# A change to a kernel

A Trainium2 kernel in raw Bass. Each change is traced through the code before it is run; then its result is given, and at the end why.

## The inputs

From the reference program:

~~~python
kernel_name = 'mk_macaron_d1_jaxref_r4_6ff480'
_drawn_inputs = setup_inputs
def setup_inputs(seed: int=0):
    np.random.seed(seed)
    _w = jnp.asarray
    def _L0_attn_setup():
        import jax, jax.numpy as jnp
        import numpy as np
        B, L, D_INNER, D_STATE, DT_RANK = (4, 256, 512, 16, 128)
        key = jax.random.key(seed)
        ks = jax.random.split(key, 4)
        x = jax.random.normal(ks[0], (B, L, D_INNER), dtype=jnp.float32)
        W_x = jax.random.normal(ks[1], (DT_RANK + 2 * D_STATE, D_INNER), dtype=jnp.float32) * 0.02
        W_dt = jax.random.uniform(ks[2], (D_INNER, DT_RANK), dtype=jnp.float32, minval=-0.1, maxval=0.1)
        b_dt = jax.random.normal(ks[3], (D_INNER,), dtype=jnp.float32) * 0.02
        A_log = jnp.log(jnp.tile(jnp.arange(1, D_STATE + 1, dtype=jnp.float32)[None, :], (D_INNER, 1)))
        D_param = jnp.ones((D_INNER,), dtype=jnp.float32)
        return {'x': x, 'W_x': W_x, 'W_dt': W_dt, 'b_dt': b_dt, 'A_log': A_log, 'D_param': D_param}
    _L0_attn_in = _L0_attn_setup()
    def _L0_ffn_setup():
        import jax, jax.numpy as jnp
        import numpy as np
        EPS = 1e-08
        def _quantize(w):
            gamma = jnp.mean(jnp.abs(w))
            return jnp.clip(jnp.round(w / (gamma + EPS)), -1.0, 1.0)
        def _bitlinear(x, w):
            return jnp.matmul(x, _quantize(w).T)
        key = jax.random.key(seed)
        k1, k2, k3, k4 = jax.random.split(key, 4)
        d, h = (512, 1408)
        x = jax.random.normal(k1, (4, 512, d), dtype=jnp.float32)
        w1 = jax.random.normal(k2, (h, d), dtype=jnp.float32)
        w2 = jax.random.normal(k3, (h, d), dtype=jnp.float32)
        w3 = jax.random.normal(k4, (d, h), dtype=jnp.float32)
        return {'x': x, 'w1': w1, 'w2': w2, 'w3': w3}
    _L0_ffn_in = _L0_ffn_setup()
    _d = {'L0_attn_x': _L0_attn_in['x'], 'L0_attn_W_x': _L0_attn_in['W_x'], 'L0_attn_W_dt': _L0_attn_in['W_dt'], 'L0_attn_b_dt': _L0_attn_in['b_dt'], 'L0_attn_A_log': _L0_attn_in['A_log'], 'L0_attn_D_param': _L0_attn_in['D_param'], 'L0_ffn_w1': _L0_ffn_in['w1'], 'L0_ffn_w2': _L0_ffn_in['w2'], 'L0_ffn_w3': _L0_ffn_in['w3']}
    _x0 = _d['L0_attn_x']
    _d['L0_attn_x'] = jax.random.normal(jax.random.fold_in(jax.random.key(seed), 1), (1, 2048, 512), dtype=_x0.dtype)
    del _x0
    return _d
def setup_inputs(seed=0):
    import zlib
    import numpy as np
    out = dict(_drawn_inputs(seed))
    spreads = {'L0_attn_D_param': (1.0, 0.6)}
    factors = {'L0_attn_W_x': 8.0, 'L0_attn_W_dt': 8.0, 'L0_attn_b_dt': 34.483, 'L0_attn_A_log': 8.0}
    for name, (base, spread) in spreads.items():
        noise = np.random.default_rng([zlib.crc32(name.encode()), seed]).standard_normal(out[name].shape)
        drawn = base * np.exp(spread * noise) if base else spread * noise
        out[name] = jnp.asarray(drawn.astype(out[name].dtype))
    for name, factor in factors.items():
        out[name] = (out[name] * factor).astype(out[name].dtype)
    return out
~~~

## The kernel

This version passes the check below. Parts that the changes do not touch are left out, as marked.

~~~python
from contextlib import ExitStack
import concourse.bass as bass
from concourse import mybir
F32 = mybir.dt.float32
F16 = mybir.dt.float16
BF16 = mybir.dt.bfloat16
ALU = mybir.AluOpType
ACT = mybir.ActivationFunctionType
P = 128
T, D, H = 2048, 512, 1408
NS, RANK = 16, 128
KD, KH = D // P, H // P
TC = 256
HR = 4
HID_RING = 8
NC = T // TC
BC = 2 * NS
BC3 = 3 * BC
LN_EPS, Q_EPS = 1e-5, 1e-8
X_SCALE = 32.0
HID_SCALE = 2 * X_SCALE
AT_PE = dict(
    up1=[0, 1, 1, 11, 11, 12, 13, 30, 30, 31, 32],
    down1=[43, 52],
    up2=[60, 60, 72, 73, 81, 83, 91, 100, 112, 112, 113],
    down2=[122, 133], mean2=11, var2=41, spread2=51, mean1=62, var1=82, spread1=93, xz=103, z0=113, z1=122,
    mean0=131, var0=142, spread0=152)
AT_ACT = dict(
    gate1=[1, 11, 11, 11, 12, 21, 21, 22, 31, 31, 32],
    hi1=[10, 12, 20, 21, 21, 30, 30, 30, 40, 40, 41],
    gate2=[61, 61, 71, 71, 81, 92, 92, 101, 111, 111, 111],
    hi2=[71, 71, 81, 90, 91, 101, 102, 110, 112, 120, 121], square2=21, std2=50, x_hi2=51, square1=71, std1=82,
    dt_raw=102, z0=111, z1=121, logs=122, square0=131, std0=140, x_hi0=150, d_xln=91, bc_mid=122)
AT_DVE = dict(
    hid1=[10, 21, 21, 22, 23, 30, 30, 32, 41, 41, 43],
    res1=[70, 70],
    hid2=[70, 80, 81, 82, 90, 103, 110, 110, 122, 122, 123],
    res2=[140, 151], centre2=22, recip2=53, norm2=60, centre1=73, recip1=92, norm1=93, centre0=133, recip0=143,
    norm0=150, bc_low=132)
AT_POOL = dict(
    lo1=[10, 11, 11, 21, 30, 30, 30, 40, 40, 40, 40],
    lo2=[70, 71, 81, 90, 101, 110, 120, 120, 121, 121, 121], fold_x2=1, fold_sq2=30, x_lo2=41, softplus=140,
    fold_x0=60, x_lo0=141, bc_rest=120, add_x1=91)
def due(times, now):
    return [n for n, t in enumerate(times) if t == now]
def macaron(nc, xT, w_xT, w_dtT, b_dt, a_log, d_param, w1T, w2T, w3T, outT):
    ctx = ExitStack()
    with ctx:
        ctx.enter_context(nc.allow_non_contiguous_dma(reason="small per-channel parameters"))
        def sb(name, shape, dt=F32):
            return ctx.enter_context(nc.sbuf_tensor(name, shape, dt))
        def pb(name, shape):
            return ctx.enter_context(nc.psum_tensor(name, shape, F32))
        def sem(name):
            return ctx.enter_context(nc.semaphore(name))
# ... lines 56 to 58 left out
        shared = sb("shared", [P, 3 * KD * H])
        w_raw = [shared[:, i * KD * H:(i + 1) * KD * H] for i in range(3)]
        taken = [0]
        def carve(n):
            at = taken[0]
            taken[0] += n * KD * TC
            assert taken[0] <= 3 * KD * H
            return shared[:, at:taken[0]].rearrange("p (n k t) -> p n k t", n=n, k=KD)
        states = carve(HR)
        dbx = carve(2)
        prod = carve(2)
        y = carve(1)
        dt = carve(2)
        u = carve(2)
        x1d = carve(2)
        sp_l = carve(1)[:, 0, :, :]
        last_state = sb("last_state", [P, NS, KD])
        wx = sb("wx", [P, KD, RANK])
        wbc = sb("wbc", [P, KD, BC3])
        wdt = sb("wdt", [P, D])
        a_neg = sb("a_neg", [P, KD, NS])
        bdt = sb("bdt", [P, KD])
        dpar = sb("dpar", [P, KD])
        mean_w = sb("mean_w", [P, P])
        ones = sb("ones", [P, P])
        ident = sb("ident", [P, P])
        sel = sb("sel", [BC3, BC], BF16)
# ... lines 86 to 100 left out
        tanh = sb("tanh", [P, 3, TC])
        hid = sb("hid", [P, HID_RING, TC])
        hid_hi = sb("hid_hi", [P, KH, TC], F16)
        hid_lo = sb("hid_lo", [P, KH, TC], F16)
        dt_raw = sb("dt_raw", [P, TC])
        bc_parts = sb("bc_parts", [BC3, 2, TC], BF16)
        bc_rest = sb("bc_rest", [BC3, TC])
        sp_e = sb("sp_e", [P, KD, TC])
        sp_t = sb("sp_t", [P, KD, TC])
        decay = [pb(f"decay{i}", [P, 2, TC]) for i in range(2)]
        bc_row = [pb(f"bc_row{i}", [P, 2, TC]) for i in range(2)]
        work = [pb(f"work{i}", [P, 2, TC]) for i in range(3)]
        stat = pb("stat", [P, 2, TC])
        gamma_bank = bc_row[0]
        ln0_bank, z1_bank, bc_bank = work[1], work[0], work[2]
        w_loaded = [[sem(f"w{m}_{q}_loaded") for q in range(KD)] for m in range(3)]
        params_loaded = sem("params_loaded")
        x_loaded = [sem("x_even_loaded"), sem("x_odd_loaded")]
        x2_free = [sem("x2_even_free"), sem("x2_odd_free")]
# ... lines 120 to 142 left out
        dt_raw_done, bc_step = sem("dt_raw_done"), sem("bc_step")
        z_done, z_read = sem("z_done"), sem("z_read")
        sp_plus1 = sem("sp_plus1")
        sp_exp, sp_w, sp_ln, sp_tail = sem("sp_exp"), sem("sp_w"), sem("sp_ln"), sem("sp_tail")
        u_done, d_xln_done, x1d_done = sem("u_done"), sem("d_xln_done"), sem("x1d_done")
        bc_done, decay_done = sem("bc_row_done"), sem("decay_done")
        dbx_done, scan_done = sem("dbx_done"), sem("scan_done")
        prod_done, y_done = sem("prod_done"), sem("y_done")
        state_saved = sem("state_saved")
        def ffn1_pass(chunk):
            return chunk if isinstance(chunk, int) and chunk < 2 else 2 * (chunk - 1)
        def ffn2_pass(chunk):
            return chunk + NC if isinstance(chunk, int) and chunk >= NC - 2 else 2 * chunk + 3
        def bank_of(which, item):
            return work[(which + item) % 3]
        def which_before(f, which):
            return which if isinstance(f, int) and f in (1, 2 * NC - 1) else 1 - which
        def hid_slot(which, h):
            return (h + which * HID_RING // 2) % HID_RING
        W1_CUT = 5
        W_CUTS = [0, 2, 5, 8, KH]
        W_DVE = [(0, 1), (0, 3)]
        DVE_QUARTERS = [sum(w <= m for w, _ in W_DVE) for m in range(3)]
        ACT_QUARTERS = [KD * (m + 1) - DVE_QUARTERS[m] for m in range(3)]
        def first(c):
            return isinstance(c, int) and c == 0
        def last(c):
            return isinstance(c, int) and c == NC - 1
        def before_last(c):
            return isinstance(c, int) and c == NC - 2
        def scan_all(engine, scan_chunk):
            scan_chunk(0, 0)
            with engine.Fori(0, (NC - 4) // 2) as i:
                for j in range(2):
                    scan_chunk(2 * i + 1 + j, (1 + j) % 2)
            for c in range(NC - 3, NC):
                scan_chunk(c, c % 2)
        def bcast(row):
            return row.unsqueeze(1).to_broadcast([P, KD, TC])
        def softplus_tail(waits, engine, c, par):
            waits.wait_ge(sp_w, c + 1)
            engine.tensor_tensor(sp_t[:, :, :], sp_e[:, :, :], sp_t[:, :, :], ALU.subtract).then_inc(sp_tail, 1)
            waits.wait_ge(sp_tail, 3 * c + 1)
            waits.wait_ge(sp_ln, c + 1)
            engine.tensor_tensor(sp_t[:, :, :], sp_l, sp_t[:, :, :], ALU.add).then_inc(sp_tail, 1)
            waits.wait_ge(sp_tail, 3 * c + 2)
            engine.tensor_tensor(dt[:, par, :, :], dt[:, par, :, :], sp_t[:, :, :], ALU.add).then_inc(sp_tail, 1)
            waits.wait_ge(sp_tail, 3 * c + 3)
            engine.tensor_tensor(u[:, par, :, :], dt[:, par, :, :], xln[:, :, :], ALU.mult).then_inc(u_done, 1)
        def fold(waits, engine, summed, count, dst, src):
            engine.tensor_tensor(dst[:, 0:2, :], src[:, 0:2, :], src[:, 2:4, :], ALU.add).then_inc(summed, 1)
            waits.wait_ge(summed, 2 * count - 1)
            engine.tensor_tensor(dst[:, 0, :], dst[:, 0, :], dst[:, 1, :], ALU.add).then_inc(summed, 1)
        def weights(m, lo, hi):
            if m < 2:
                return ((q1, q2)[m][:, :, lo * P:hi * P],
                        w_raw[m].rearrange("p (k h) -> p k h", k=KD)[:, :, lo * P:hi * P])
            return q3[:, lo:hi, :], w_raw[m].rearrange("p (h d) -> p h d", h=KH)[:, lo:hi, :]
        block = ctx.enter_context(nc.Block())
        @block.sync
        def _(sp):
# ... lines 204 to 207 left out
            def load_x(par, tok):
                nc.sync.dma_start(x_in[:, par, :, :], x_v[:, :, tok]).then_inc(x_loaded[par], 16)
# ... lines 210 to 225 left out
            nc.sync.dma_start(wdt[:, :], w_dtT).then_inc(params_loaded, 16)
            nc.sync.dma_start(a_neg[:, :, :], a_log.rearrange("(k p) n -> p k n", p=P)).then_inc(params_loaded, 16)
            nc.sync.dma_start(bdt[:, :], b_dt.rearrange("(k p) -> p k", p=P)).then_inc(params_loaded, 16)
            nc.sync.dma_start(dpar[:, :], d_param.rearrange("(k p) -> p k", p=P)).then_inc(params_loaded, 16)
            def tokens(c):
                return slice(c * TC, (c + 1) * TC) if isinstance(c, int) else bass.ds(c * TC, TC)
            def scan_chunk(c, par):
                if not last(c) and not before_last(c):
                    sp.wait_ge(down_read, 2 if first(c) else 4 * c)
                    load_x(par, tokens(c + 2))
                if not first(c):
                    sp.wait_ge(down_read, 2 * ffn2_pass(c - 1) + 2)
                    store(c - 1, 1 - par)
            def store(c, par):
                nc.sync.dma_start(out_v[:, :, tokens(c)], x2[:, par, :, :]).then_inc(x2_free[par], 16)
# ... lines 241 to 249 left out
            def mm(out, lhsT, rhs, start, stop):
                return nc.tensor.matmul(out, lhsT, rhs, start=start, stop=stop)
# ... lines 252 to 268 left out
            def ln_spread_of(i, count, bank=stat):
                pe.wait_ge(ln_rstd[i], count)
                for j in range(TC // P):
                    ins = mm(bank[:, 1, j * P:(j + 1) * P], rstd[i][:, j:j + 1].to_broadcast([P, P]), ident[:, :], True, True)
                ins.then_inc(ln_spread[i], 1)
# ... lines 274 to 313 left out
            def project_bc(c, bank):
                for k in range(KD):
                    ins = mm(bank[0:BC3, 1, :], wbc[:, k, :], xln[:, k, :], k == 0, k == KD - 1)
                ins.then_inc(bc_mm, 1)
# ... lines 318 to 327 left out
            def spread(bank, j, row, par):
                return mm(bc_row[bank][:, j, :], sel[:, row:row + 1].to_broadcast([BC3, P]), bc_parts[:, par, :], True, True)
# ... lines 330 to 390 left out
            def beside_scan(c, now):
                if not first(c):
                    if now == AT_PE["mean2"]:
                        if last(c):
                            pe.wait_ge(z_read, KD * NC)
                        else:
                            pe.wait_ge(ln_out[0], c + 2)
                        ln_mean_of(2, c, None)
                    if now == AT_PE["var2"]:
                        ln_var_of(2, c, True)
                    if now == AT_PE["spread2"]:
                        ln_spread_of(2, c)
                if not last(c):
                    if now == AT_PE["mean1"]:
                        pe.wait_ge(down_read, 2 * ffn1_pass(c + 1) + 2)
                        if first(c):
                            pe.wait_ge(z_read, KD)
                        else:
                            pe.wait_ge(ln_out[2], c)
                        ln_mean_of(1, c + 2, x1)
                    if now == AT_PE["var1"]:
                        ln_var_of(1, c + 2)
                    if now == AT_PE["spread1"]:
                        ln_spread_of(1, c + 2)
                    if now == AT_PE["xz"]:
                        project_dt_raw(c + 1)
                        project_bc(c + 1, stat)
                    if now == AT_PE["z0"]:
                        project_dt(c + 1, 0, stat)
                    if now == AT_PE["z1"]:
                        project_dt(c + 1, 1, stat)
                if not last(c) and not before_last(c):
                    if now == AT_PE["mean0"]:
                        pe.wait_ge(z_read, KD * (c + 2))
                        ln_mean_of(0, c + 3, None)
                    if now == AT_PE["var0"]:
                        ln_var_of(0, c + 3)
                    if now == AT_PE["spread0"]:
                        ln_spread_of(0, c + 3)
                if not last(c):
                    for h in due(AT_PE["up1"], now):
                        if h == 0:
                            pe.wait_ge(ln_hi[0], c + 2)
                            pe.wait_ge(ln_lo[0], c + 2)
                        ffn_up(ffn1_pass(c + 1), 0, h)
                    for pair in due(AT_PE["down1"], now):
                        ffn_down(ffn1_pass(c + 1), 0, pair)
                if not first(c):
                    for h in due(AT_PE["up2"], now):
                        if h == 0:
                            pe.wait_ge(ln_hi[2], c)
                            pe.wait_ge(ln_lo[2], c)
                        ffn_up(ffn2_pass(c - 1), 1, h)
                    for pair in due(AT_PE["down2"], now):
                        ffn_down(ffn2_pass(c - 1), 1, pair)
            def scan_chunk(c, par):
                for s in range(NS):
                    if s < NS - 1:
                        rows(c, s + 1, par)
                    elif not last(c):
                        rows(c + 1, 0, 1 - par)
                    for place in range(4):
                        beside_scan(c, 10 * s + place)
# ... lines 454 to 467 left out
        def _(act):
            def ln_square_of(i, count):
                act.wait_ge(ln_centred[i], count)
                nc.scalar.activation(square[i][:, :, :], centred[i][:, :, :], ACT.Square).then_inc(ln_square[i], 1)
            def ln_std_of(i, count, bank=stat):
                act.wait_ge(ln_var[i], count)
                s = 1.0 if i == 1 else 1.0 / X_SCALE
                e = 0 if i == 1 else 1
                nc.scalar.activation(std[i][:, :], bank[:, 1, 0:TC // P], ACT.Sqrt, scale=s * s,
                                     bias=zero_eps[:, e:e + 1]).then_inc(ln_std[i], 1)
# ... lines 478 to 483 left out
            def gate(f, which, h):
                if not (isinstance(f, int) and KH * f + h < 3):
                    act.wait_ge(hid_done, KH * f + h - (2 if h > 2 else 0))
                act.wait_ge(up_done, KH * f + h + 1)
                nc.scalar.activation(tanh[:, h % 3, :], bank_of(which, h)[:, 0, :], ACT.Tanh,
                                     scale=0.5 / X_SCALE).then_inc(tanh_done, 1)
            def hidden_hi(f, which, h):
                unit = KH * f + h
                act.wait_ge(hid_done, unit + 1)
                if h == 0 and not (isinstance(f, int) and f == 0):
                    act.wait_ge(down_done, 2 * f)
                nc.scalar.activation(hid_hi[:, h, :], hid[:, hid_slot(which, h), :], ACT.Copy).then_inc(hi_done, 1)
            def read_dt_raw(c):
                act.wait_ge(dt_raw_mm, c + 1)
                if not first(c):
                    act.wait_ge(bc_mm, c + 1)
                nc.scalar.activation(dt_raw[:, :], stat[:, 0, :], ACT.Copy).then_inc(dt_raw_done, 1)
            def read_bc(c, par):
                act.wait_ge(bc_step, 5 * c)
                nc.scalar.activation(bc_rest[:, :], stat[0:BC3, 1, :], ACT.Copy)
                if not (isinstance(c, int) and c < 2):
                    act.wait_ge(bc_done, NS * (c - 1) + 2)
                nc.scalar.activation(bc_parts[:, par, :], stat[0:BC3, 1, :], ACT.Copy).then_inc(bc_step, 1)
            def bc_middle(c, par):
                act.wait_ge(bc_step, 5 * c + 2)
                for r in range(1, 3):
                    rows_of = slice(r * BC, (r + 1) * BC)
                    nc.scalar.activation(bc_parts[rows_of, par, :], bc_rest[rows_of, :], ACT.Copy).then_inc(bc_step, 1)
            def d_times_xln(c, par):
                act.wait_ge(ln_out[1], c + 1)
                if not (isinstance(c, int) and c < 2):
                    act.wait_ge(y_done, NS * (c - 2) + 1)
                for m in range(KD):
                    ins = nc.scalar.activation(x1d[:, par, m, :], xln[:, m, :], ACT.Copy, scale=dpar[:, m:m + 1])
                ins.then_inc(d_xln_done, 1)
            def read_z(c, m, par, bank=stat):
                act.wait_ge(z_done, 2 * c + m // 2 + 1)
                nc.scalar.activation(sp_e[:, m, :], bank[:, m % 2, :], ACT.Abs, bias=bdt[:, m:m + 1])
                nc.scalar.activation(dt[:, par, m, :], bank[:, m % 2, :], ACT.Relu,
                                     bias=bdt[:, m:m + 1]).then_inc(z_read, 1)
            def softplus_logs(c):
                act.wait_ge(z_read, KD * (c + 1))
                nc.scalar.activation(sp_e[:, :, :], sp_e[:, :, :], ACT.Exp, scale=-1.0).then_inc(sp_exp, 1)
                act.wait_ge(sp_exp, c + 1)
                if not first(c):
                    nc.scalar.activation(sp_t[:, :, :], sp_e[:, :, :], ACT.Identity, bias=ones[:, 0:1]).then_inc(sp_plus1, 1)
                    act.wait_ge(sp_plus1, c)
                    nc.scalar.activation(sp_t[:, :, :], sp_t[:, :, :], ACT.Identity, bias=minus_one[:, 0:1]).then_inc(sp_w, 1)
                nc.scalar.activation(sp_l, sp_e[:, :, :], ACT.Ln, bias=ones[:, 0:1]).then_inc(sp_ln, 1)
            def save_state(c, n):
                act.wait_ge(scan_done, KD * (NS * c + n + 1))
                nc.scalar.activation(last_state[:, n, :], states[:, n % HR, :, TC - 1], ACT.Copy).then_inc(state_saved, 1)
            def decays(c, n, par, pair):
                g = NS * c + n
                if n == 0 and pair == 0:
                    act.wait_ge(sp_tail, 3 * (c + 1))
                if not (isinstance(g, int) and g == 0):
                    act.wait_ge(scan_done, KD * (g - 1) + 2 * pair + 2)
                for j in range(2):
                    k = 2 * pair + j
                    ins = nc.scalar.activation(decay[pair][:, j, :], dt[:, par, k, :], ACT.Exp,
                                               scale=a_neg[:, k, n:n + 1])
                ins.then_inc(decay_done, 1)
            def sum_abs(m, q):
                n_tiles = KD if m < 2 else KH
                width = H if m < 2 else D
                lo, hi = n_tiles * q // KD * width, n_tiles * (q + 1) // KD * width
                act.wait_ge(w_loaded[m][q], 16)
                dump = (q1, q2, q3)[m][:, :, :].rearrange("p a b -> p (a b)")
                nc.scalar.activation(dump[:, lo:hi], w_raw[m][:, lo:hi], ACT.Abs,
                                     accum_out=part_sum[:, m, q:q + 1]).then_inc(abs_summed_act, 1)
            act.wait_ge(consts_ready, 3)
            ln_square_of(0, 1)
            sum_abs(0, 0)
# ... lines 558 to 573 left out
            ln_std_of(0, 2, ln0_bank)
            act.wait_ge(params_loaded, 16 * 8)
            nc.scalar.activation(a_neg[:, :, :], a_neg[:, :, :], ACT.Exp).then_inc(a_exp, 1)
            act.wait_ge(a_exp, 1)
            nc.scalar.activation(a_neg[:, :, :], a_neg[:, :, :], ACT.Copy, scale=-1.0).then_inc(a_ready, 1)
            act.wait_ge(a_ready, 1)
            for m in range(KD):
                read_z(0, m, 0, stat if m < 2 else z1_bank)
# ... lines 582 to 585 left out
            def beside_scan(c, par, now):
                if not first(c):
                    if now == AT_ACT["std2"]:
                        ln_std_of(2, c)
                    if now == AT_ACT["square2"]:
                        ln_square_of(2, c)
                    if now == AT_ACT["x_hi2"]:
                        ln_hi_of(2, c, None if isinstance(c, int) and c == 1 else ffn2_pass(c - 2))
                if not last(c):
                    if now == AT_ACT["std1"]:
                        ln_std_of(1, c + 2)
                    if now == AT_ACT["square1"]:
                        ln_square_of(1, c + 2)
                    if now == AT_ACT["dt_raw"]:
                        read_dt_raw(c + 1)
                        read_bc(c + 1, 1 - par)
                    if now == AT_ACT["d_xln"]:
                        d_times_xln(c + 1, 1 - par)
                    if now == AT_ACT["bc_mid"]:
                        bc_middle(c + 1, 1 - par)
                    if now == AT_ACT["z0"]:
                        for m in range(2):
                            read_z(c + 1, m, 1 - par)
                    if now == AT_ACT["z1"]:
                        for m in range(2, KD):
                            read_z(c + 1, m, 1 - par)
                    if now == AT_ACT["logs"]:
                        softplus_logs(c + 1)
                if not last(c) and not before_last(c):
                    if now == AT_ACT["square0"]:
                        ln_square_of(0, c + 3)
                    if now == AT_ACT["std0"]:
                        ln_std_of(0, c + 3)
                    if now == AT_ACT["x_hi0"]:
                        ln_hi_of(0, c + 3, ffn1_pass(c + 1))
                if not last(c):
                    for h in due(AT_ACT["gate1"], now):
                        gate(ffn1_pass(c + 1), 0, h)
                    for h in due(AT_ACT["hi1"], now):
                        hidden_hi(ffn1_pass(c + 1), 0, h)
                if not first(c):
                    for h in due(AT_ACT["gate2"], now):
                        gate(ffn2_pass(c - 1), 1, h)
                    for h in due(AT_ACT["hi2"], now):
                        hidden_hi(ffn2_pass(c - 1), 1, h)
            def scan_chunk(c, par):
                for s in range(NS):
                    beside_scan(c, par, 10 * s)
                    for pair in range(2):
                        if s < NS - 1:
                            decays(c, s + 1, par, pair)
                        elif not last(c):
                                decays(c + 1, 0, 1 - par, pair)
                        if pair == 0 and s > 0:
                            save_state(c, s - 1)
                        elif pair == 0 and not first(c):
                            save_state(c - 1, NS - 1)
                        beside_scan(c, par, 10 * s + pair + 1)
            scan_all(act, scan_chunk)
            ln_square_of(2, NC)
            ln_std_of(2, NC)
            ln_hi_of(2, NC, ffn2_pass(NC - 2))
            for h in range(KH):
                gate(ffn2_pass(NC - 1), 1, h)
                if h:
                    hidden_hi(ffn2_pass(NC - 1), 1, h - 1)
            hidden_hi(ffn2_pass(NC - 1), 1, KH - 1)
        @block.vector
        def _(dve):
            def centre(i, count, src, bank=stat):
                dve.wait_ge(ln_mean[i], count)
                nc.vector.tensor_tensor(centred[i][:, :, :], src, bcast(bank[:, 0, :]), ALU.subtract).then_inc(ln_centred[i], 1)
            def invert_std(i, count):
                dve.wait_ge(ln_std[i], count)
                nc.vector.reciprocal(rstd[i][:, :], std[i][:, :]).then_inc(ln_rstd[i], 1)
            def normalise(i, count, out, bank=stat):
                dve.wait_ge(ln_spread[i], count)
                nc.vector.tensor_tensor(out[:, :, :], centred[i][:, :, :], bcast(bank[:, 1, :]), ALU.mult).then_inc(ln_out[i], 1)
            def hidden(f, which, h):
                unit = KH * f + h
# ... lines 666 to 670 left out
                nc.vector.scalar_tensor_tensor(out=hid[:, hid_slot(which, h), :], in0=tanh[:, h % 3, :], scalar=1.0,
                                               in1=bank_of(which, h)[:, 1, :], op0=ALU.add, op1=ALU.mult).then_inc(hid_done, 1)
            def residual(f, which, pair, dst, src):
                dve.wait_ge(down_done, 2 * f + pair + 1)
                two = slice(2 * pair, 2 * pair + 2)
                nc.vector.scalar_tensor_tensor(out=dst[:, two, :], in0=bank_of(which, KH + pair)[:, :, :], scalar=0.5 / HID_SCALE,
                                               in1=src[:, two, :], op0=ALU.mult, op1=ALU.add).then_inc(down_read, 1)
            def bc_low(c, par):
                dve.wait_ge(bc_step, 5 * c + 4)
                nc.vector.tensor_tensor(bc_parts[2 * BC:BC3, par, :], bc_rest[2 * BC:BC3, :], bc_parts[2 * BC:BC3, par, :],
                                        ALU.subtract).then_inc(bc_step, 1)
            def split_first_bc():
# ... lines 683 to 685 left out
                dve.wait_ge(bc_step, 1)
                nc.vector.tensor_tensor(bc_rest[:, :], bc_bank[0:BC3, 1, :], parts, ALU.subtract).then_inc(bc_step, 1)
                dve.wait_ge(bc_step, 2)
                nc.vector.tensor_copy(parts[BC:2 * BC], bc_rest[BC:2 * BC, :]).then_inc(bc_step, 1)
                nc.vector.tensor_copy(parts[2 * BC:BC3], bc_rest[2 * BC:BC3, :]).then_inc(bc_step, 1)
                bc_low(0, 0)
            def make_first_x1d():
                dve.wait_ge(ln_out[1], 1)
                dve.wait_ge(params_loaded, 16 * 8)
                for m in range(KD):
                    ins = nc.vector.scalar_tensor_tensor(out=x1d[:, 0, m, :], in0=xln[:, m, :], scalar=dpar[:, m:m + 1],
                                                         in1=x1[:, m, :], op0=ALU.mult, op1=ALU.add)
                ins.then_inc(x1d_done, 1)
            def first_softplus_w():
                dve.wait_ge(sp_exp, 1)
                nc.vector.tensor_scalar(sp_t[:, :, :], sp_e[:, :, :], 1.0, -1.0, ALU.add, ALU.add).then_inc(sp_w, 1)
            def times_b(c, n, par):
                g = NS * c + n
                if n == 0:
                    dve.wait_ge(u_done, c + 1)
                dve.wait_ge(bc_done, g + 1)
                if not (isinstance(g, int) and g < 2):
                    dve.wait_ge(scan_done, KD * (g - 1))
                nc.vector.tensor_tensor(dbx[:, n % 2, :, :], u[:, par, :, :], bcast(bc_row[(n + 1) % 2][:, 0, :]),
                                        ALU.mult).then_inc(dbx_done, 1)
            def scans(c, n, pair):
                g = NS * c + n
                dve.wait_ge(dbx_done, g + 1)
                dve.wait_ge(decay_done, 2 * g + pair + 1)
                if pair == 0 and not (isinstance(g, int) and g < HR):
                    dve.wait_ge(state_saved, g - HR + 1)
                for j in range(2):
                    k = 2 * pair + j
                    state = 0.0 if first(c) else last_state[:, n, k:k + 1]
                    nc.vector.tensor_tensor_scan(out=states[:, n % HR, k, :], data0=decay[pair][:, j, :],
                                                 data1=dbx[:, n % 2, k, :], initial=state,
                                                 op0=ALU.mult, op1=ALU.add).then_inc(scan_done, 1)
            def times_c(c, n, par):
                g = NS * c + n
                dve.wait_ge(scan_done, KD * (g + 1))
                dve.wait_ge(bc_done, g + 3)
                if not (isinstance(g, int) and g < 2):
                    dve.wait_ge(y_done, g - 1)
                nc.vector.tensor_tensor(prod[:, n % 2, :, :], states[:, n % HR, :, :], bcast(bc_row[(n + 1) % 2][:, 1, :]),
                                        ALU.mult).then_inc(prod_done, 1)
            nc.vector.memset(mean_w[:, :], 1.0 / D).then_inc(consts_ready, 1)
            nc.vector.memset(ones[:, :], 1.0).then_inc(consts_ready, 1)
            nc.vector.memset(minus_one[:, :], -1.0)
            nc.vector.memset(zero_eps[:, 0:1], LN_EPS)
            nc.vector.memset(zero_eps[:, 1:2], LN_EPS / (X_SCALE * X_SCALE)).then_inc(consts_ready, 1)
            def threshold(m):
                dve.wait_ge(gamma_summed, m + 1)
                nc.vector.tensor_scalar(gam[:, m:m + 1], gamma_bank[:, 0, m:m + 1], 1.0 / (D * H), Q_EPS, ALU.mult, ALU.add).then_inc(thr_step, 1)
                dve.wait_ge(thr_step, 3 * m + 1)
                nc.vector.tensor_scalar(thr[:, m, 0:1], gam[:, m:m + 1], 0.5, None, ALU.mult).then_inc(thr_step, 1)
                nc.vector.tensor_scalar(thr[:, m, 1:2], gam[:, m:m + 1], -0.5, None, ALU.mult).then_inc(thr_step, 1)
                dve.wait_ge(thr_step, 3 * m + 3)
            centre(0, 1, x_in[:, 0, :, :])
# ... lines 744 to 793 left out
            times_b(0, 0, 0)
            def beside_scan(c, par, now):
                if not first(c):
                    if now == AT_DVE["centre2"]:
                        centre(2, c, x2[:, 1 - par, :, :])
                    if now == AT_DVE["recip2"]:
                        invert_std(2, c)
                    if now == AT_DVE["norm2"]:
                        normalise(2, c, centred[2])
                    for pair in due(AT_DVE["res2"], now):
                        residual(ffn2_pass(c - 1), 1, pair, x2[:, 1 - par, :, :], x2[:, 1 - par, :, :])
                if not last(c):
                    for pair in due(AT_DVE["res1"], now):
                        if pair == 0:
                            dve.wait_ge(x1d_done, c + 1)
                        residual(ffn1_pass(c + 1), 0, pair, x1, x_in[:, 1 - par, :, :])
                    if now == AT_DVE["centre1"]:
                        centre(1, c + 2, x1[:, :, :])
                    if now == AT_DVE["recip1"]:
                        invert_std(1, c + 2)
                    if now == AT_DVE["bc_low"]:
                        bc_low(c + 1, 1 - par)
                    if now == AT_DVE["norm1"]:
                        normalise(1, c + 2, xln)
                if not last(c) and not before_last(c):
                    if now == AT_DVE["centre0"]:
                        centre(0, c + 3, x_in[:, par, :, :])
                    if now == AT_DVE["recip0"]:
                        invert_std(0, c + 3)
                    if now == AT_DVE["norm0"]:
                        normalise(0, c + 3, centred[0])
                if not last(c):
                    for h in due(AT_DVE["hid1"], now):
                        hidden(ffn1_pass(c + 1), 0, h)
                if not first(c):
                    for h in due(AT_DVE["hid2"], now):
                        hidden(ffn2_pass(c - 1), 1, h)
            def scan_chunk(c, par):
                for s in range(NS):
                    beside_scan(c, par, 10 * s)
                    scans(c, s, 0)
                    beside_scan(c, par, 10 * s + 1)
                    if s > 0:
                        times_c(c, s - 1, par)
                    elif not first(c):
                        times_c(c - 1, NS - 1, 1 - par)
                    beside_scan(c, par, 10 * s + 2)
                    if s < NS - 1:
                        times_b(c, s + 1, par)
                    elif not last(c):
                        times_b(c + 1, 0, 1 - par)
                    beside_scan(c, par, 10 * s + 3)
                    scans(c, s, 1)
            scan_all(dve, scan_chunk)
            times_c(NC - 1, NS - 1, (NC - 1) % 2)
            dve.wait_ge(x2_free[(NC - 1) % 2], 8 * (NC - 2) + 16)
            dve.wait_ge(y_done, NS * NC - 1)
            dve.wait_ge(prod_done, NS * NC)
            nc.vector.tensor_tensor(x2[:, (NC - 1) % 2, :, :], y[:, 0, :, :], prod[:, (NS - 1) % 2, :, :], ALU.add).then_inc(y_done, 1)
            dve.wait_ge(y_done, NS * NC)
            fold(dve, nc.vector, fold_x[2], NC, square[2], x2[:, (NC - 1) % 2, :, :])
            centre(2, NC, x2[:, (NC - 1) % 2, :, :])
# ... lines 856 to 866 left out
        def _(pool):
            def ln_lo_of(i, count, f):
                pool.wait_ge(ln_hi[i], count)
                which = 0 if i == 0 else 1
                nc.gpsimd.tensor_tensor(x_lo[:, which, :, :], centred[i][:, :, :], x_hi[:, which, :, :],
                                        ALU.subtract).then_inc(ln_lo[i], 1)
            def hidden_lo(f, which, h):
                unit = KH * f + h
                pool.wait_ge(hi_done, unit + 1)
                nc.gpsimd.tensor_tensor(hid_lo[:, h, :], hid[:, hid_slot(which, h), :], hid_hi[:, h, :], ALU.subtract).then_inc(lo_done, 1)
            def fold_squares(i, count):
                pool.wait_ge(ln_square[i], count)
                fold(pool, nc.gpsimd, fold_sq[i], count, square[i], square[i])
            def add_y(c, n, par):
                g = NS * c + n
                if n == 0:
                    pool.wait_ge(x1d_done, c + 1)
                elif n == NS - 1:
                    pool.wait_ge(x2_free[par], 8 * (c - par) + 16)
                if not (isinstance(g, int) and g == 0):
                    pool.wait_ge(y_done, g)
                pool.wait_ge(prod_done, g + 1)
                nc.gpsimd.tensor_tensor(x2[:, par, :, :] if n == NS - 1 else y[:, 0, :, :],
                                        x1d[:, par, :, :] if n == 0 else y[:, 0, :, :],
                                        prod[:, n % 2, :, :], ALU.add).then_inc(y_done, 1)
            for par in range(2):
                nc.gpsimd.memset(x2[:, par, 0, 0:1], 0.0).then_inc(x2_free[par], 16)
            nc.gpsimd.memset(sel[:, :], 0.0).then_inc(sel_zeroed, 1)
            pool.wait_ge(sel_zeroed, 1)
            for r in range(3):
                nc.gpsimd.affine_select(out=sel[:, :], in_=sel[:, :], compare_op=ALU.not_equal, fill=1.0,
                                        base=-r * BC, pattern=[[-1, BC]], channel_multiplier=1).then_inc(sel_step, 1)
                pool.wait_ge(sel_step, r + 1)
            nc.gpsimd.memset(ident[:, :], 0.0).then_inc(ident_zeroed, 1)
            pool.wait_ge(ident_zeroed, 1)
            nc.gpsimd.affine_select(out=ident[:, :], in_=ident[:, :], compare_op=ALU.not_equal, fill=1.0,
                                    base=0, pattern=[[-1, P]], channel_multiplier=1).then_inc(ident_ready, 1)
# ... lines 904 to 906 left out
            for h in range(2):
                hidden_lo(0, 0, h)
            pool.wait_ge(thr_step, 9)
            for i in range(2):
                q, w = weights(2, W_CUTS[2 + i], W_CUTS[3 + i])
                nc.gpsimd.tensor_scalar(q, w, thr[:, 2, 1:2], None, ALU.is_lt).then_inc(below_pool, 1)
                for h in range(2 * i + 2, 2 * i + 4):
                    hidden_lo(0, 0, h)
            for h in range(6, KH):
                hidden_lo(0, 0, h)
            pool.wait_ge(ln_var[0], 1)
            pool.wait_ge(x_loaded[1], 16)
            fold(pool, nc.gpsimd, fold_x[0], 2, square[0], x_in[:, 1, :, :])
            fold_squares(0, 2)
            ln_lo_of(0, 2, 0)
            def beside_scan(c, par, now):
                if not first(c):
                    if now == AT_POOL["fold_x2"]:
                        pool.wait_ge(y_done, NS * c)
                        fold(pool, nc.gpsimd, fold_x[2], c, square[2], x2[:, 1 - par, :, :])
                    if now == AT_POOL["fold_sq2"]:
                        fold_squares(2, c)
                    if now == AT_POOL["x_lo2"]:
                        ln_lo_of(2, c, None)
                if not last(c) and now == AT_POOL["bc_rest"]:
                    pool.wait_ge(bc_step, 5 * c + 6)
                    nc.gpsimd.tensor_tensor(bc_rest[:, :], bc_rest[:, :], bc_parts[:, 1 - par, :], ALU.subtract).then_inc(bc_step, 1)
                if not last(c) and now == AT_POOL["add_x1"]:
                    pool.wait_ge(d_xln_done, c + 1)
                    nc.gpsimd.tensor_tensor(x1d[:, 1 - par, :, :], x1d[:, 1 - par, :, :], x1[:, :, :], ALU.add).then_inc(x1d_done, 1)
                if not last(c) and now == AT_POOL["softplus"]:
                    softplus_tail(pool, nc.gpsimd, c + 1, 1 - par)
                if not last(c) and not before_last(c):
                    if now == AT_POOL["fold_x0"]:
                        pool.wait_ge(x_loaded[par], 8 * (c + 2 - par) + 16)
                        fold(pool, nc.gpsimd, fold_x[0], c + 3, square[0], x_in[:, par, :, :])
                    if now == AT_POOL["x_lo0"]:
                        ln_lo_of(0, c + 3, None)
                if not last(c):
                    for h in due(AT_POOL["lo1"], now):
                        hidden_lo(ffn1_pass(c + 1), 0, h)
                if not first(c):
                    for h in due(AT_POOL["lo2"], now):
                        hidden_lo(ffn2_pass(c - 1), 1, h)
            def scan_chunk(c, par):
                for s in range(NS):
                    beside_scan(c, par, 10 * s)
                    if s > 0:
                        add_y(c, s - 1, par)
                    elif not first(c):
                        add_y(c - 1, NS - 1, 1 - par)
                    beside_scan(c, par, 10 * s + 1)
# ... lines 959 to 961 left out
def kernel(L0_attn_x, L0_attn_W_x, L0_attn_W_dt, L0_attn_b_dt, L0_attn_A_log, L0_attn_D_param,
# ... lines 963 to 966 left out
    def laid(a):
        return np.ascontiguousarray(a)
# ... lines 969 to 980 left out
    args = [nc.dram_tensor(name, a.shape, mybir.dt.from_np(a.dtype), kind="ExternalInput").ap()
            for name, a in arrays.items()]
    out = nc.dram_tensor("outT", (D, T), F32, kind="ExternalOutput").ap()
# ... lines 984 to 987 left out
~~~

## The check

Each version is built for the chip and then run in the instruction-level simulator with its race detector on. The run must end, and the outputs must be finite and agree with the reference within bounds. A version can fail by a data race, a semaphore race, a deadlock, NaN or inf, wrong values, a read of memory that it has not written, or a refusal by the build. The simulator fills memory that was never written with NaN and refuses most reads of bytes that still belong to an earlier tile. The race detector takes semaphore waits and drains, with what follows from them, as order. Queue order serves between TensorE's matmuls and transposes, except in the row-tile case below; on another engine it does not order a compute instruction's write after an earlier compute instruction's read, whatever the distance. It also counts as data races, when nothing orders them, two engines on one PSUM bank and 32-partition quadrant, reads included; two matmuls from different row tiles of one tiling mode into one bank and quadrant; and two Pool instructions in which different Q7 cores both read or both write the same 16 partitions, the cores being counted from each operand's start partition. A wait on an engine's compute instruction covers its earlier compute instructions. Most reads of SBUF or PSUM bytes last written under another tensor's name are refused, padding included.

## Change 1, to the kernel above

~~~diff
--- before.py
+++ after.py
@@ -30,7 +30,7 @@
     hi1=[10, 12, 20, 21, 21, 30, 30, 30, 40, 40, 41],
     gate2=[61, 61, 71, 71, 81, 92, 92, 101, 111, 111, 111],
     hi2=[71, 71, 81, 90, 91, 101, 102, 110, 112, 120, 121], square2=21, std2=50, x_hi2=51, square1=71, std1=82,
-    dt_raw=102, z0=111, z1=121, logs=122, square0=131, std0=140, x_hi0=150, d_xln=91, bc_mid=122)
+    dt_raw=102, z0=111, z1=121, logs=122, square0=131, std0=140, x_hi0=150, d_xln=91, bc_mid=122, first_decay=150)
 AT_DVE = dict(
     hid1=[10, 21, 21, 22, 23, 30, 30, 32, 41, 41, 43],
     res1=[70, 70],
@@ -40,7 +40,7 @@
 AT_POOL = dict(
     lo1=[10, 11, 11, 21, 30, 30, 30, 40, 40, 40, 40],
     lo2=[70, 71, 81, 90, 101, 110, 120, 120, 121, 121, 121], fold_x2=1, fold_sq2=30, x_lo2=41, softplus=140,
-    fold_x0=60, x_lo0=141, bc_rest=120, add_x1=91)
+    fold_x0=60, x_lo0=141, bc_rest=120, add_x1=91, carry_low=141, carry_high=11)
 def due(times, now):
     return [n for n, t in enumerate(times) if t == now]
 def macaron(nc, xT, w_xT, w_dtT, b_dt, a_log, d_param, w1T, w2T, w3T, outT):
@@ -65,7 +65,6 @@
             assert taken[0] <= 3 * KD * H
             return shared[:, at:taken[0]].rearrange("p (n k t) -> p n k t", n=n, k=KD)
         states = carve(HR)
-        dbx = carve(2)
         prod = carve(2)
         y = carve(1)
         dt = carve(2)
@@ -73,6 +72,10 @@
         x1d = carve(2)
         sp_l = carve(1)[:, 0, :, :]
         last_state = sb("last_state", [P, NS, KD])
+        decay = sb("decay", [P, 2, KD, TC])
+        first_exp = sb("first_exp", [P, NS, KD])
+        first_decay = sb("first_decay", [P, NS, KD])
+        carry = sb("carry", [P, NS, KD])
         wx = sb("wx", [P, KD, RANK])
         wbc = sb("wbc", [P, KD, BC3])
         wdt = sb("wdt", [P, D])
@@ -107,7 +110,7 @@
         bc_rest = sb("bc_rest", [BC3, TC])
         sp_e = sb("sp_e", [P, KD, TC])
         sp_t = sb("sp_t", [P, KD, TC])
-        decay = [pb(f"decay{i}", [P, 2, TC]) for i in range(2)]
+        dbx = pb("dbx", [P, KD, TC])
         bc_row = [pb(f"bc_row{i}", [P, 2, TC]) for i in range(2)]
         work = [pb(f"work{i}", [P, 2, TC]) for i in range(3)]
         stat = pb("stat", [P, 2, TC])
@@ -149,6 +152,8 @@
         dbx_done, scan_done = sem("dbx_done"), sem("scan_done")
         prod_done, y_done = sem("prod_done"), sem("y_done")
         state_saved = sem("state_saved")
+        decay_zeroed, first_exp_done = sem("decay_zeroed"), sem("first_exp_done")
+        first_decay_done, carry_done, fix_done = sem("first_decay_done"), sem("carry_done"), sem("fix_done")
         def ffn1_pass(chunk):
             return chunk if isinstance(chunk, int) and chunk < 2 else 2 * (chunk - 1)
         def ffn2_pass(chunk):
@@ -188,6 +193,9 @@
             waits.wait_ge(sp_tail, 3 * c + 2)
             engine.tensor_tensor(dt[:, par, :, :], dt[:, par, :, :], sp_t[:, :, :], ALU.add).then_inc(sp_tail, 1)
             waits.wait_ge(sp_tail, 3 * c + 3)
+            if not first(c):
+                engine.tensor_tensor(first_exp[:, :, :], a_neg[:, :, :].rearrange("p k n -> p n k"),
+                                     dt[:, par, :, 0].unsqueeze(1).to_broadcast([P, NS, KD]), ALU.mult).then_inc(first_exp_done, 1)
             engine.tensor_tensor(u[:, par, :, :], dt[:, par, :, :], xln[:, :, :], ALU.mult).then_inc(u_done, 1)
         def fold(waits, engine, summed, count, dst, src):
             engine.tensor_tensor(dst[:, 0:2, :], src[:, 0:2, :], src[:, 2:4, :], ALU.add).then_inc(summed, 1)
@@ -531,19 +539,22 @@
                     nc.scalar.activation(sp_t[:, :, :], sp_t[:, :, :], ACT.Identity, bias=minus_one[:, 0:1]).then_inc(sp_w, 1)
                 nc.scalar.activation(sp_l, sp_e[:, :, :], ACT.Ln, bias=ones[:, 0:1]).then_inc(sp_ln, 1)
             def save_state(c, n):
-                act.wait_ge(scan_done, KD * (NS * c + n + 1))
+                act.wait_ge(scan_done, NS * c + n + 1)
                 nc.scalar.activation(last_state[:, n, :], states[:, n % HR, :, TC - 1], ACT.Copy).then_inc(state_saved, 1)
             def decays(c, n, par, pair):
                 g = NS * c + n
                 if n == 0 and pair == 0:
                     act.wait_ge(sp_tail, 3 * (c + 1))
-                if not (isinstance(g, int) and g == 0):
-                    act.wait_ge(scan_done, KD * (g - 1) + 2 * pair + 2)
+                if pair == 0 and not (isinstance(g, int) and g < 2):
+                    act.wait_ge(scan_done, g - 1)
                 for j in range(2):
                     k = 2 * pair + j
-                    ins = nc.scalar.activation(decay[pair][:, j, :], dt[:, par, k, :], ACT.Exp,
+                    ins = nc.scalar.activation(decay[:, n % 2, k, 1:TC], dt[:, par, k, 1:TC], ACT.Exp,
                                                scale=a_neg[:, k, n:n + 1])
                 ins.then_inc(decay_done, 1)
+            def first_decays(c):
+                act.wait_ge(first_exp_done, c)
+                nc.scalar.activation(first_decay[:, :, :], first_exp[:, :, :], ACT.Exp).then_inc(first_decay_done, 1)
             def sum_abs(m, q):
                 n_tiles = KD if m < 2 else KH
                 width = H if m < 2 else D
@@ -611,6 +622,8 @@
                             read_z(c + 1, m, 1 - par)
                     if now == AT_ACT["logs"]:
                         softplus_logs(c + 1)
+                    if now == AT_ACT["first_decay"]:
+                        first_decays(c + 1)
                 if not last(c) and not before_last(c):
                     if now == AT_ACT["square0"]:
                         ln_square_of(0, c + 3)
@@ -704,25 +717,32 @@
                 if n == 0:
                     dve.wait_ge(u_done, c + 1)
                 dve.wait_ge(bc_done, g + 1)
-                if not (isinstance(g, int) and g < 2):
-                    dve.wait_ge(scan_done, KD * (g - 1))
-                nc.vector.tensor_tensor(dbx[:, n % 2, :, :], u[:, par, :, :], bcast(bc_row[(n + 1) % 2][:, 0, :]),
+                if not (isinstance(g, int) and g < 1):
+                    dve.wait_ge(scan_done, g)
+                nc.vector.tensor_tensor(dbx[:, :, :], u[:, par, :, :], bcast(bc_row[(n + 1) % 2][:, 0, :]),
                                         ALU.mult).then_inc(dbx_done, 1)
-            def scans(c, n, pair):
+            def add_carry(c, n):
                 g = NS * c + n
                 dve.wait_ge(dbx_done, g + 1)
-                dve.wait_ge(decay_done, 2 * g + pair + 1)
-                if pair == 0 and not (isinstance(g, int) and g < HR):
+                if n == 0 or n == NS // 2:
+                    dve.wait_ge(carry_done, 2 * (c - 1) + (1 if n == 0 else 2))
+                nc.vector.tensor_tensor(dbx[:, :, 0], dbx[:, :, 0], carry[:, n, :], ALU.add).then_inc(fix_done, 1)
+            def scan(c, n):
+                g = NS * c + n
+                if first(c):
+                    dve.wait_ge(dbx_done, g + 1)
+                else:
+                    dve.wait_ge(fix_done, NS * (c - 1) + n + 1)
+                dve.wait_ge(decay_done, 2 * g + 2)
+                if not (isinstance(g, int) and g < HR):
                     dve.wait_ge(state_saved, g - HR + 1)
-                for j in range(2):
-                    k = 2 * pair + j
-                    state = 0.0 if first(c) else last_state[:, n, k:k + 1]
-                    nc.vector.tensor_tensor_scan(out=states[:, n % HR, k, :], data0=decay[pair][:, j, :],
-                                                 data1=dbx[:, n % 2, k, :], initial=state,
-                                                 op0=ALU.mult, op1=ALU.add).then_inc(scan_done, 1)
+                nc.vector.tensor_tensor_scan(out=states[:, n % HR, :, :].rearrange("p k t -> p (k t)"),
+                                             data0=decay[:, n % 2, :, :].rearrange("p k t -> p (k t)"),
+                                             data1=dbx[:, :, :].rearrange("p k t -> p (k t)"), initial=0.0,
+                                             op0=ALU.mult, op1=ALU.add).then_inc(scan_done, 1)
             def times_c(c, n, par):
                 g = NS * c + n
-                dve.wait_ge(scan_done, KD * (g + 1))
+                dve.wait_ge(scan_done, g + 1)
                 dve.wait_ge(bc_done, g + 3)
                 if not (isinstance(g, int) and g < 2):
                     dve.wait_ge(y_done, g - 1)
@@ -731,6 +751,7 @@
             nc.vector.memset(mean_w[:, :], 1.0 / D).then_inc(consts_ready, 1)
             nc.vector.memset(ones[:, :], 1.0).then_inc(consts_ready, 1)
             nc.vector.memset(minus_one[:, :], -1.0)
+            nc.vector.memset(decay[:, :, :, 0:1], 0.0).then_inc(decay_zeroed, 1)
             nc.vector.memset(zero_eps[:, 0:1], LN_EPS)
             nc.vector.memset(zero_eps[:, 1:2], LN_EPS / (X_SCALE * X_SCALE)).then_inc(consts_ready, 1)
             def threshold(m):
@@ -831,7 +852,7 @@
             def scan_chunk(c, par):
                 for s in range(NS):
                     beside_scan(c, par, 10 * s)
-                    scans(c, s, 0)
+                    scan(c, s)
                     beside_scan(c, par, 10 * s + 1)
                     if s > 0:
                         times_c(c, s - 1, par)
@@ -843,7 +864,11 @@
                     elif not last(c):
                         times_b(c + 1, 0, 1 - par)
                     beside_scan(c, par, 10 * s + 3)
-                    scans(c, s, 1)
+                    if s < NS - 1 and not first(c):
+                        add_carry(c, s + 1)
+                    elif s == NS - 1 and not last(c):
+                        add_carry(c + 1, 0)
+            dve.wait_ge(decay_zeroed, 1)
             scan_all(dve, scan_chunk)
             times_c(NC - 1, NS - 1, (NC - 1) % 2)
             dve.wait_ge(x2_free[(NC - 1) % 2], 8 * (NC - 2) + 16)
@@ -877,6 +902,13 @@
             def fold_squares(i, count):
                 pool.wait_ge(ln_square[i], count)
                 fold(pool, nc.gpsimd, fold_sq[i], count, square[i], square[i])
+            def carries(c, half):
+                some = slice(half * NS // 2, (half + 1) * NS // 2)
+                pool.wait_ge(state_saved, NS * (c - 1) + (half + 1) * NS // 2)
+                if half == 0:
+                    pool.wait_ge(first_decay_done, c)
+                nc.gpsimd.tensor_tensor(carry[:, some, :], first_decay[:, some, :], last_state[:, some, :],
+                                        ALU.mult).then_inc(carry_done, 1)
             def add_y(c, n, par):
                 g = NS * c + n
                 if n == 0:
@@ -936,6 +968,10 @@
                     nc.gpsimd.tensor_tensor(x1d[:, 1 - par, :, :], x1d[:, 1 - par, :, :], x1[:, :, :], ALU.add).then_inc(x1d_done, 1)
                 if not last(c) and now == AT_POOL["softplus"]:
                     softplus_tail(pool, nc.gpsimd, c + 1, 1 - par)
+                if not last(c) and now == AT_POOL["carry_low"]:
+                    carries(c + 1, 0)
+                if not first(c) and now == AT_POOL["carry_high"]:
+                    carries(c, 1)
                 if not last(c) and not before_last(c):
                     if now == AT_POOL["fold_x0"]:
                         pool.wait_ge(x_loaded[par], 8 * (c + 2 - par) + 16)
~~~

### Trace

1. Hunks in order, without judgement.
- AT_ACT gains `first_decay=150`; AT_POOL gains `carry_low=141, carry_high=11`.
- `dbx` leaves the carve of `shared`. New SBUF tensors are `decay` [P,2,KD,TC] and `first_exp`, `first_decay`, `carry`, each [P,NS,KD].
- The two PSUM `decay` banks go, and PSUM `dbx` [P,KD,TC] arrives.
- Five new semaphores.
- `softplus_tail` gains a product into `first_exp` for c > 0.
- ACT: `save_state` waits on a per-g `scan_done`. `decays` writes columns 1:TC of slot n % 2 and waits `scan_done >= g - 1` at pair 0. `first_decays` is new.
- DVE: `times_b` writes the single `dbx` after `scan_done >= g`. `add_carry` is new. Two half scans become one `scan` over all k, which waits `decay_done >= 2g + 2`. `times_c` counts per g. There is a memset of `decay[..., 0:1]`.
- DVE loop: `scan(c, s)` stands where `scans(c, s, 0)` stood, and `add_carry` where `scans(c, s, 1)` stood.
- Pool: `carries` is placed at 141 and 11.

2. PSUM space and operands. `dbx` takes 4 * 256 * 4 = 4096 bytes, two banks; `decay` took two. With bc_row 2, work 3 and stat 1 the total stays at eight. `times_b` reads SBUF `u` and PSUM `bc_row`. `scan` reads SBUF `decay` and PSUM `dbx`. `add_carry` reads PSUM `dbx` and SBUF `carry`. Each has one PSUM tensor input, and PSUM writes are fp32. Only DVE touches the dbx banks, so no second engine can collide there. Pool's new operands are all SBUF.

3. SBUF. Growth is 8192 + 3 * 256 = 8960 bytes. Tensor declarations are left out, so the total cannot be formed.

4. Does the shifted carve put a buffer over raw weights still being read? dt is now 7168 to 9216 and u 9216 to 11264, both in w_raw[1]; x1d and sp_l are in w_raw[2]. The first writers are `read_z(0, ...)` after `z_done` for dt and `make_first_x1d` after `ln_out[1]` for x1d. Both need xln of chunk 0, hence x1, hence the down products of pass 0 over all of q1, q2 and q3. Quantisation has therefore read the raw weights by then. The quantise lines themselves are left out, but the data dependence holds.

5. Values. Column 0 of `decay` is zero, so the flattened scan restarts at each k with `dbx[:, k, 0]`. For c > 0 that element has gained exp(a_neg * dt[0]) * last_state, which is the carried term. The layouts [P,NS,KD] agree after the rearrange. The arithmetic is right.

6. Ordering of the small buffers.
- `carries(c+1, 0)` waits `state_saved >= 16c + 8`. That follows scan(c,7), which follows fix (c,7), so the old `carry` half has been read.
- `save_state(c, 0)` waits for scan(c,0), which waited on fix_done, hence on carry_done 2(c-1)+1, hence on the Pool read of last_state. The upper half is covered the same way through add_carry(c,8).
- `first_exp` is rewritten after Pool waited on `first_decay_done` one chunk earlier. `first_decay` is rewritten after `first_exp_done`, which follows `carries(c, 1)` on Pool.
- `dbx` is rewritten after `scan_done >= g`. `decay` slot g % 2 is rewritten after scan g-2.

No race appears here.

7. Can Pool at 141 and ACT at 150 block each other? `carries(c+1, 0)` needs ACT's `first_decays` at 150, and that needs Pool's product at 140, already issued. ACT up to 150 needs scan(c,13) and PE work that does not need Pool past 141. Pool also already waits at 141 for `x_hi0` of ACT 150 through `x_lo0`. No cycle shows.

8. The DVE wait that moved. Formerly `scans(c, s, 0)` needed `decay_done >= 2g + 1`, and pair 1 was needed only at the end of s. Now, at the start of s, DVE needs 2g + 2. That second increment comes from `decays(c, s, par, 1)`, which ACT issues in its own iteration s-1, after `beside_scan(c, par, 10 * (s-1) + 1)`. The question is whether any ACT item at 10(s-1)+1 needs a DVE item placed at 10s+1 or later.

9. Second-pass items first. hi2 h=1 at ACT 71 needs hid2 h=1 at DVE 80, which runs before scan(c,8). h=5 at 101 needs DVE 103, in the same s. h=10 at 121 needs 123, in the same s. hi1 h=3 and h=4 at 21 need DVE 22 and 23. All of these come before the next scan.

10. First-pass gates. gate1 = [1, 11, 11, 11, 12, ...], so h=2 stands at ACT 11. `gate` waits `hid_done >= KH * f + h - (2 if h > 2 else 0)`. For h=2 nothing is subtracted, giving KH * f + 2. hid1 = [10, 21, 21, ...]: unit h=0 at DVE 10, unit h=1 at DVE 21. So ACT 11 needs DVE 21.

11. Chunk 0 by hand, f = ffn1_pass(1) = 1, KH * f = 11.
- Pass 0 leaves hid_done at 11. Each unit increments once through `hidden`; a few of its waits are left out.
- decay_done is 2 once g=0 is ready. The call is in left-out lines, but the old exact count 2g + pair + 1 fixes it.
- ACT s=0 issues decays(0,1) for both pairs: decay_done 4.
- ACT s=1, pair 0: decays(0,2) gives 5. `save_state(0, 0)` passes after scan(0,0). Then beside_scan(11): gate h=1 needs 12, supplied by DVE 10. Gate h=2 needs 13, and ACT stops until DVE 21.
- DVE s=1: beside 10 makes hid_done 12. scan(0,1) needs decay_done 4, present. times_c(0,0) and times_b(0,2) follow.
- DVE s=2: nothing in beside 20 raises hid_done. `scan(0, 2)` waits `decay_done >= 6`, and the value is 5.
- The sixth increment is `decays(0, 2, 0, 1)`, behind the stopped gate in ACT's queue. hid unit 12, at DVE 21, is behind `scan(0, 2)` in DVE's queue.

12. Does anything else break this cycle? `hid_done` is raised only by DVE's `hidden`, and `decay_done` only by ACT's `decays`. ScalarE and VectorE queues are strict FIFO, as the Trainium skill's TensorE page on the clock gate states, so neither engine passes its blocked wait. In the old code `scans(0, 2, 0)` asked for 5, which was present. DVE then reached 21, and ACT went on to pair 1 before the late half scan asked for 6.

13. Weighing. The cycle between ACT's gate h=2 at place 11 and DVE's `scan(0, 2)` is certain on every schedule, and it is met in the first chunk, before any carry is used. Steps 4 to 7 found no race or wrong value ahead of it. The unformed SBUF total is only a possible refusal. The forecast is a deadlock.

Verdict before the run: it deadlocks (chance of passing: 3 in 100).

### Result

The version deadlocked.

~~~text
DeadlockException: Deadlock detected!
simulate(): machine quiescent with 43 timeline(s) still parked — deadlock:
  core 0 I-10065: parked on SemWait { wait: SyncWait { sync_type: semaphore, id: 171, ant_name: Some("down_read"), wait_mode: sem_ge_reg, wait_value: None, wait_reg: Some("SP_tmp_85") }, receive_overhead_ns: 0 }
  core 0 I-4764: parked on SemWait { wait: SyncWait { sync_type: semaphore, id: 167, ant_name: Some("hid_done"), wait_mode: sem_ge_imm, wait_value: Some(13), wait_reg: None }, receive_overhead_ns: 4 }
  core 0 I-598: parked on SemWait { wait: SyncWait { sync_type: semaphore, id: 167, ant_name: Some("hid_done"), wait_mode: sem_ge_imm, wait_value: Some(13), wait_reg: None }, receive_overhead_ns: 29 }
~~~

## Trying a fix

Steps 10 and 11 found it: the `hid_done` waits for 13 match `gate` h=2 at ACT place 11, whose unit stands at DVE place 21, behind `scan(0, 2)`. `down_read` is a consequence. The message prints three of 43 timelines. The unit must precede that scan.

~~~diff
--- before.py
+++ after.py
@@ -33,5 +33,5 @@
     dt_raw=102, z0=111, z1=121, logs=122, square0=131, std0=140, x_hi0=150, d_xln=91, bc_mid=122, first_decay=150)
 AT_DVE = dict(
-    hid1=[10, 21, 21, 22, 23, 30, 30, 32, 41, 41, 43],
+    hid1=[10, 20, 21, 22, 23, 30, 30, 32, 41, 41, 43],
     res1=[70, 70],
     hid2=[70, 80, 81, 82, 90, 103, 110, 110, 122, 122, 123],
~~~

At place 20 the unit needs only gate h=1, which ACT issues ahead of gate h=2. `hid_done` then reaches 13 before `scan(0, 2)`, so ACT can issue the second decay pair. The other ACT items at places ending in 1 need DVE items no later than the next scan. Unit order and buffer waits stay. The remaining risk is a left-out wait in `hidden` or `rows`, or a race that the deadlock hid. Chance of passing: 85 in 100.

The patched version passed the check.

The run confirms that moving hid1's h=1 from place 21 to 20 breaks the cycle in the simulator; the patched version was not run on a chip. The patch cures the fault and keeps the single `scan`; it gives up only having that unit after `scan(c, 2)`. "needs only gate h=1" leans on left-out lines of `hidden`. "The unit must precede that scan" was too strict: the gate may instead stand after the second decay pair. Moving gate1's h=2 and h=3 to 12 would do that; it is untried. Two different instructions are parked on `hid_done` for 13, and `gate` h=2 of this pass accounts for only one; the message names no engine, so the other is not identified by the printed lines.

## Why change 1 failed

The deciding rule comes from the wait counts in the code and the Trainium skill's statement that the ScalarE and VectorE queues are strict FIFO. By that rule a chip would hang too; not run there. Before the change, `scans(0, 2, 0)` asked only for the first pair's count, and pair 1 was asked for at the end of the iteration, after DVE had issued the unit that the gate awaited.

The trace in hindsight. Steps 8, 10 and 11 decided it, and their counts hold when recounted. Step 11 took `decay_done` = 2 for g = 0 from a call in left-out lines, inferred from the old exact counts, and step 4 leaned on left-out quantise lines. The printed waits agree with the `hid_done` half of step 11; the excerpt prints no `decay_done` wait, so that half rests on the code. Step 3's open space total was settled once the failing version was built and simulated, and the patched version has the same tensors. Its pass bears out, within the simulator, the clean findings of steps 6 and 7.

To carry over. When two half-steps with separate semaphore counts are merged into one that waits for the later count at the earlier place, check what the producer's in-order queue issues between the two increments, and whether any of it waits on work queued behind the merged step.
